# Transformer layer: relative-bias attention, then a top-2 mixture of eight experts

A Trainium2 kernel in raw Bass, and a series of changes to it. Each change is traced through the code, then its result is given.

The kernel runs attention block by block, with 512 tokens and 16 heads to a block, sorting each block's token rows by expert in DRAM, and then runs the experts over tiles of 256 rows. In the expert phase the sync engine loads rows and weights, the tensor engine transposes and multiplies, the scalar engine copies and applies Gelu and Tanh, the vector engine combines and weighs, and the GPSIMD engine adds the results into `out` by indirect DMA. Each engine has its own program, and semaphores are the only order between them. The experts' SBUF tile buffers are slices of attention's probability buffers, two or four to a kind, and every expert loop but the scatters' runs one to four tiles ahead. The first and last turns are written out with known tile numbers, and a runtime loop covers the turns between, four tiles to a turn.

## The inputs

The reference program's inputs, by name, type and shape:

~~~text
L0_attn_hidden_states: float32 [16, 512, 128]
L0_attn_Wq: float32 [128, 128]
L0_attn_bq: float32 [128]
L0_attn_Wk: float32 [128, 128]
L0_attn_bk: float32 [128]
L0_attn_Wv: float32 [128, 128]
L0_attn_bv: float32 [128]
L0_attn_Wo: float32 [128, 128]
L0_attn_bo: float32 [128]
L0_attn_rel_bias: float32 [32, 16]
L0_ffn_W1: float32 [8, 128, 512]
L0_ffn_b1: float32 [8, 512]
L0_ffn_W2: float32 [8, 512, 128]
L0_ffn_b2: float32 [8, 128]
L0_ffn_Wg: float32 [128, 8]
L0_ffn_bg: float32 [8]
~~~

## The kernel

This version passes the check below. Parts that the changes do not touch are left out, as marked.

~~~python
from contextlib import ExitStack
import numpy as np
import concourse.bass as bass
from concourse import mybir
from concourse.alu_op_type import AluOpType as ALU
F32 = mybir.dt.float32
BF16 = mybir.dt.bfloat16
F16 = mybir.dt.float16
I32 = mybir.dt.int32
U32 = mybir.dt.uint32
ACT = mybir.ActivationFunctionType
AXX = mybir.AxisListType.X
P = 128
S = 512
D = 128
H = 16
HD = D // H
T = S // P
BUCKETS = 32
FAR = 59
HALF = 64
NPARTS = 3
STACK = NPARTS * NPARTS * HD
STEPS = (S // HALF - 1) * NPARTS
ROWS1 = STACK + STEPS
ROWS2 = ROWS1 + NPARTS
UH = 8
BW = 2 * HALF - 6
B1W = P + HALF
FWD = 192
BIAS_SCALE = 16.0
LOW_SCALE = 2048.0
LEAD = 12
EPS = 1e-5
RSQRT_SEED = 1597463007.0
NEWTON = 3
LN_STEPS = 4 + 3 * NEWTON
E = 8
TOPK = 2
DFF = 512
FT = DFF // P
TILE = 2 * P
TJ = TILE // P
ROW = D + 4
ID_COL, W_COL = D, D + 1
C_IDS = 0
C_IOTA8 = C_IDS + T
C_SIGN = C_IOTA8 + E
C_BASE = C_SIGN + E
C_PADID = C_BASE + E
C_IOTA = C_PADID + TJ
DEEP = 4
class Seq:
    def __init__(self, i, p):
        self.i, self.p, self.b = i, p, 2 * i + p
    def next(self, k):
        return Seq(self.i + (self.p + k) // 2, (self.p + k) % 2)
    @property
    def known(self):
        return isinstance(self.b, int)
def layer(nc, ctx, nb, io, out):
    sb = lambda name, shape, dt: ctx.enter_context(nc.sbuf_tensor(name, shape, dt))
    pb = lambda name, shape, dt: ctx.enter_context(nc.psum_tensor(name, shape, dt))
    sem = lambda name: ctx.enter_context(nc.semaphore(name))
    dram = lambda name, shape, dt: nc.dram_tensor(name, shape, dt, kind="Internal").ap()
# ... lines 66 to 169 left out
    onehot = flat0[0:BUCKETS, at:at + S]
    spare = [pt[n][:].rearrange("p a t s -> p (a t s)") for n in range(2)]
    cut = lambda n, at, width: spare[n][:, at:at + width]
    per_expert = tokens // TILE
    few = cut(0, 0, E * per_expert).rearrange("p (e n) -> p e n", e=E)
    before = cut(0, 1024, ntiles * E).rearrange("p (n e) -> p n e", e=E)
    weighed = cut(0, 2048, ntiles * E).rearrange("p (n e) -> p n e", e=E)
    tcount = cut(0, 3072, E)
    tsum = cut(0, 3088, E)
    cnt = cut(0, 3104, E)
    one8 = cut(0, 3120, E)
    tab_e = cut(0, 3136, ntiles)
    tab_t = cut(0, 3264, ntiles)
    tab_r = cut(0, 3392, ntiles)
    gelu = [cut(1, 4 * TILE * n, 4 * TILE).rearrange("p (f n) -> p f n", f=FT) for n in range(2)]
    tanh = [cut(1, 4 * TILE * (2 + n), 4 * TILE).rearrange("p (f n) -> p f n", f=FT) for n in range(2)]
    acts = [cut(1, 4 * TILE * (4 + n), 4 * TILE).rearrange("p (f n) -> p f n", f=FT) for n in range(2)]
    xg = [cut(1, 6144 + TJ * ROW * n, TJ * ROW).rearrange("p (j r) -> p j r", j=TJ) for n in range(DEEP)]
    xgt = [cut(1, 7200 + TILE * n, TILE) for n in range(2)]
    w1t = [cut(0, 3520 + DFF * n, DFF) for n in range(2)]
    yw = [cut(0, 6912 + TJ * D * n, TJ * D).rearrange("p (j d) -> p j d", j=TJ) for n in range(2)]
    b1t = [cut(0, 7424 + DFF // 2 * n, DFF // 2)[0:NPARTS].bitcast(BF16) for n in range(2)]
    ids = [cut(0, 7936 + 4 * n, TJ).bitcast(U32) for n in range(DEEP)]
    wts = [cut(0, 7952 + 4 * n, TJ) for n in range(DEEP)]
    b1rows = vp[0][0:NPARTS].rearrange("s t h c -> s (t h c)").bitcast(BF16)
    b2rows = spare[0][0:NPARTS, 4864:4864 + E * DFF // 2].bitcast(BF16)
    hp = [s2p[n][:].rearrange("p b (f n) -> p (b f) n", n=TILE) for n in range(2)]
    xgtp = [s1p[n][:, 0:TILE] for n in range(2)]
    yp = [pvp[:, 0:TJ * D].rearrange("p (j d) -> p j d", j=TJ), misc[:, 0:TJ * D].rearrange("p (j d) -> p j d", j=TJ)]
    bias_consts_in = sem("bias_consts_in")
    consts_in = sem("consts_in")
    ones_set = sem("ones_set")
    bias_ps = sem("bias_ps")
    bias_sb = sem("bias_sb")
    bias_out = sem("bias_out")
    toep_in = sem("toep_in")
    bias_chain = sem("bias_chain")
    steps_set = sem("steps_set")
    steps_out = sem("steps_out")
# ... lines 209 to 255 left out
    table_chain = sem("table_chain")
    pads_set = sem("pads_set")
    padded = sem("padded")
    tables_set = sem("tables_set")
    xg_in = [sem(f"xg_in{n}") for n in range(DEEP)]
    meta_set = sem("meta_set")
    xgt_full = sem("xgt_full")
    xgt_set = sem("xgt_set")
    h_full = sem("h_full")
    functions_set = sem("functions_set")
    silu_set = sem("silu_set")
    acts_set = sem("acts_set")
    y_full = sem("y_full")
    y_set = sem("y_set")
    y_out = sem("y_out")
    w1_in = [sem(f"w1_in{n}") for n in range(2)]
    rows_doubled = sem("rows_doubled")
    dummy_out = sem("dummy_out")
    dispatch_started = sem("dispatch_started")
    stats_seen = sem("stats_seen")
    logits_seen = sem("logits_seen")
    split_started = sem("split_started")
    add_started = sem("add_started")
    double_started = sem("double_started")
    LAST = nb - 1
    PROLOGUE = ["xt0", "q0", "k0", "v0", "xt1", "q1", "k1", "m0"]
    SLOT = ["gate", "rank", "m_mid", "v", "xt", "q", "k", "out", "m_end", "rowst"]
    TAIL = ["gate_a", "rank_a", "out", "rowst", "gate_b", "rank_b"]
    def slot_jobs(b):
        jobs = list(SLOT)
        if b == 0:
# ... lines 287 to 294 left out
    def misc_count(seq, job):
        if not seq.known:
            return len(PROLOGUE) + len(slot_jobs(0)) + len(slot_jobs(1)) + len(SLOT) * (seq.b - 2) + SLOT.index(job) + 1
        before = len(PROLOGUE) + sum(len(slot_jobs(b)) for b in range(min(seq.b, nb)))
        return before + (TAIL if seq.b > LAST else slot_jobs(seq.b)).index(job) + 1
    def out_count(seq):
        return misc_count(seq.next(1), "out")
    def head_no(seq, h):
        return H * seq.b + h
    def slots(emit, eng):
        emit(Seq(0, 0))
        emit(Seq(0, 1))
        if nb > 4:
            with eng.Fori(1, nb // 2 - 1) as i:
                emit(Seq(i, 0))
                emit(Seq(i, 1))
        emit(Seq(nb // 2 - 1, 0))
        emit(Seq(nb // 2 - 1, 1))
    def ahead(seq, h):
        g = h + LEAD
        s = seq.next(g // H)
        return None if s.known and s.b > LAST else (s, g % H)
    def unit_buf(seq, h):
        return 2 * seq.p + h // UH
    def unit_no(seq, h):
        return 2 * seq.b + h // UH
    turns = ntiles // DEEP
    def tile_loop(emit, eng):
        emit(0)
        with eng.Fori(1, turns - 1) as m:
            emit(m)
        emit(turns - 1)
    def at_least(eng, sem_, value, from_):
        if not isinstance(from_, int) or from_ >= 0:
            eng.wait_ge(sem_, value)
    by_tile = lambda ap: ap.rearrange("(j p) r -> p j r", p=P)
    def experts_loads(sp):
        sp.wait_ge(pv_done, 4 * T * nb)
        sp.dma_start(b2rows.rearrange("s (e f) -> s e f", e=E)[:, :, 0:D], b_scr[:, E * DFF:].rearrange("s (e d) -> s e d", e=E)).then_inc(brow_in, 16)
        sp.wait_ge(pads_set, 2)
        for e in range(E):
            row = sp.value_load(tab_pad[0:1, e:e + 1], min_val=0, max_val=E * region)
            sp.dma_start(by_tile(disp[bass.ds(row, TILE)]), padrows[:]).then_inc(padded, 16)
        sp.wait_ge(brow_in, 32)
        sp.wait_ge(w_in, 32)
        sp.wait_ge(tables_set, 1)
        sp.wait_ge(padded, 16 * (E + 1))
        sp.wait_ge(dispatched, 16 * TOPK * T * nb)
        def load_tile(n, k):
            row = sp.value_load(tab_row[0:1, bass.ds(n, 1)], min_val=0, max_val=E * region)
            at_least(sp, xgt_full, n - DEEP + 1, n - DEEP)
            at_least(sp, meta_set, n - DEEP + 1, n - DEEP)
            sp.dma_start(xg[k], by_tile(disp[bass.ds(row, TILE)])).then_inc(xg_in[k], 16)
        def load_w1(n, k):
            off = sp.value_load(tab_off[0:1, bass.ds(n, 1)], min_val=0, max_val=(E - 1) * DFF)
            at_least(sp, h_full, n - 1, n - 2)
            sp.dma_start(w1t[k % 2], w1[:, bass.ds(off, DFF)]).then_inc(w1_in[k % 2], 16)
            sp.dma_start(b1t[k % 2], b1rows[:, bass.ds(off, DFF)]).then_inc(w1_in[k % 2], 16)
        for n in range(DEEP):
            load_tile(n, n)
            if n < 2:
                load_w1(n, n)
        def turn(m):
            for k in range(DEEP):
                n = DEEP * m + k
                left = ntiles - n if isinstance(n, int) else DEEP
                if left > DEEP or not isinstance(n, int):
                    load_tile(n + DEEP, k)
                if left > 2:
                    load_w1(n + 2, (k + 2) % DEEP)
        tile_loop(turn, sp)
        sp.wait_ge(y_out, 32 * ntiles)
    def experts_products(pe):
        pe.wait_ge(w_in, 32)
        pe.wait_ge(brow_in, 32)
        pe.wait_ge(bcol_set, 2)
        pe.wait_ge(tables_set, 1)
        def transpose_rows(n, k, m):
            pe.wait_ge(xg_in[k], 16 * (m + 1))
            at_least(pe, xgt_set, n - 1, n - 2)
            for j in range(TJ):
                mm = nc.tensor.transpose(xgtp[k % 2][:, P * j:P * j + P], xg[k][:, j, 0:D], ident[:])
            mm.then_inc(xgt_full, 1)
        def hidden(n, k, uses):
            pe.wait_ge(w1_in[k % 2], 32 * uses)
            pe.wait_ge(xgt_set, n + 1)
            at_least(pe, silu_set, n - 1, n - 2)
            for f in range(FT):
                nc.tensor.matmul(hp[k % 2][:, f, :], w1t[k % 2][:, P * f:P * f + P], xgt[k % 2], start=True, stop=False)
                mm = nc.tensor.matmul(hp[k % 2][:, f, :], b1t[k % 2][:, P * f:P * f + P], ones3[:], start=False, stop=True)
            mm.then_inc(h_full, 1)
        def back(n, k):
            off = pe.value_load(tab_off[0:1, bass.ds(n, 1)], min_val=0, max_val=(E - 1) * DFF)
            pe.wait_ge(acts_set, n + 1)
            at_least(pe, y_set, n - 1, n - 2)
            for j in range(TJ):
                for f in range(FT):
                    nc.tensor.matmul(yp[k % 2][:, j, :], acts[k % 2][:, f, P * j:P * j + P], w2[:, bass.ds(off + P * f, D)],
                                     start=(f == 0), stop=False)
                mm = nc.tensor.matmul(yp[k % 2][:, j, :], ones3[:, 0:P], b2rows[:, bass.ds(off, D)], start=False, stop=True)
            mm.then_inc(y_full, 1)
        for n in range(2):
            transpose_rows(n, n, 0)
        hidden(0, 0, 1)
        transpose_rows(2, 2, 0)
        hidden(1, 1, 1)
        def turn(m):
            for k in range(DEEP):
                n = DEEP * m + k
                left = ntiles - n if isinstance(n, int) else DEEP
                if left > 3:
                    transpose_rows(n + 3, (k + 3) % DEEP, m + (k + 3) // DEEP)
                if left > 2:
                    hidden(n + 2, (k + 2) % DEEP, (DEEP // 2) * m + (k + 2) // 2 + 1)
                back(n, k)
        tile_loop(turn, pe)
    def experts_functions(act):
        act.wait_ge(tables_set, 1)
        def copy_rows(n, k):
            act.wait_ge(xgt_full, n + 1)
            at_least(act, h_full, n - 1, n - 2)
            nc.scalar.copy(xgt[k % 2], xgtp[k % 2]).then_inc(xgt_set, 1)
        def functions(n, k):
            act.wait_ge(h_full, n + 1)
            at_least(act, acts_set, n - 1, n - 2)
            nc.scalar.activation(gelu[k % 2], hp[k % 2], ACT.Gelu, scale=tab_gelu[:, bass.ds(n, 1)])
            nc.scalar.activation(tanh[k % 2], hp[k % 2], ACT.Tanh, scale=tab_half[:, bass.ds(n, 1)]).then_inc(functions_set, 1)
        for n in range(2):
            copy_rows(n, n)
        functions(0, 0)
        copy_rows(2, 2)
        functions(1, 1)
        def turn(m):
            for k in range(DEEP):
                n = DEEP * m + k
                left = ntiles - n if isinstance(n, int) else DEEP
                if left > 3:
                    copy_rows(n + 3, (k + 3) % DEEP)
                if left > 2:
                    functions(n + 2, (k + 2) % DEEP)
        tile_loop(turn, act)
    def chain_on(eng, sem_, before):
        done = [0]
        def link(ins):
            done[0] += 1
            ins.then_inc(sem_, 1)
            return eng.wait_ge(sem_, before + done[0])
        return link
    def experts_vectors(dve):
        link = chain_on(dve, table_chain, 0)
        link(nc.vector.tensor_copy(tab_pad, counts[:])).then_inc(pads_set, 1)
        link(nc.vector.tensor_tensor(cnt, counts[:], numbers[:, C_BASE:C_BASE + E], ALU.subtract))
        link(nc.vector.tensor_scalar(cnt, cnt, 1.0 / TILE, None, ALU.mult))
        wide = (P, E, per_expert)
        link(nc.vector.tensor_tensor(few, numbers[:, C_IOTA:C_IOTA + per_expert].rearrange("p (o n) -> p o n", o=1).to_broadcast(wide),
# ... lines 450 to 463 left out
        link(nc.vector.tensor_scalar(tab_off, tab_e, float(DFF), None, ALU.mult))
        link(nc.vector.tensor_reduce(tab_silu, weighed[:, :, 0:E - 1], AXX, ALU.add))
        link(nc.vector.tensor_scalar(tab_gelu, tab_silu, -1.0, 1.0, ALU.mult, ALU.add))
        link(nc.vector.tensor_scalar(tab_half, tab_silu, 0.5, None, ALU.mult))
        link(nc.vector.scalar_tensor_tensor(tab_r, tab_e, float(region), tab_t, ALU.mult, ALU.add))
        link(nc.vector.tensor_scalar(tab_t, tab_r, -1.0, float(E * region), ALU.mult, ALU.add))
        link(nc.vector.tensor_tensor(tab_t, tab_t, before[:, :, E - 1], ALU.mult))
        nc.vector.tensor_tensor(tab_row, tab_r, tab_t, ALU.add).then_inc(tables_set, 1)
        def take_numbers(n, k, m):
            dve.wait_ge(xg_in[k], 16 * (m + 1))
            at_least(dve, y_out, 32 * (n - DEEP + 1), n - DEEP)
            nc.vector.tensor_copy(ids[k], xg[k][:, :, ID_COL])
            nc.vector.tensor_copy(wts[k], xg[k][:, :, W_COL]).then_inc(meta_set, 1)
        def activations(n, k):
            dve.wait_ge(functions_set, n + 1)
            nc.vector.scalar_tensor_tensor(tanh[k % 2], tanh[k % 2], tab_silu[:, bass.ds(n, 1)], hp[k % 2], ALU.add, ALU.mult).then_inc(silu_set, 1)
            dve.wait_ge(silu_set, n + 1)
            at_least(dve, y_full, n - 1, n - 2)
            nc.vector.scalar_tensor_tensor(acts[k % 2], tanh[k % 2], 0.5, gelu[k % 2], ALU.mult, ALU.add).then_inc(acts_set, 1)
        def weigh(n, k):
            dve.wait_ge(y_full, n + 1)
            at_least(dve, y_out, 32 * (n - 1), n - 2)
            for j in range(TJ):
                ins = nc.vector.tensor_scalar(yw[k % 2][:, j, :], yp[k % 2][:, j, :], wts[k][:, j:j + 1], None, ALU.mult)
            ins.then_inc(y_set, 1)
        dve.wait_ge(tables_set, 1)
        for n in range(2):
            take_numbers(n, n, 0)
        activations(0, 0)
        def turn(m):
            for k in range(DEEP):
                n = DEEP * m + k
                left = ntiles - n if isinstance(n, int) else DEEP
                if left > 1:
                    activations(n + 1, (k + 1) % DEEP)
                weigh(n, k)
                if left > 2:
                    take_numbers(n + 2, (k + 2) % DEEP, m + (k + 2) // DEEP)
        tile_loop(turn, dve)
    def experts_scatters(pool):
        pool.wait_ge(x2_out, 16 * nb)
        pool.wait_ge(dummy_out, 16)
        def turn(m):
            for k in range(DEEP):
                n = DEEP * m + k
                at_least(pool, y_out, 32 * n, n - 1)
                pool.wait_ge(y_set, n + 1).then_inc(add_started, 1)
                for j in range(TJ):
                    pool.indirect_dma_start(out, bass.IndirectOffsetOnAxis(ids[k][:, j:j + 1], 0), yw[k % 2][:, j, :], None, compute_op=ALU.add).then_inc(y_out, 16)
        tile_loop(turn, pool)
    block = ctx.enter_context(nc.Block())
    @block.sync
    def _(sp):
        for dst, src in ((rel[:], io["rel"]), (onehot, io["onehot"]), (stepmask, io["stepmask"])):
            sp.dma_start(dst, src).then_inc(bias_consts_in, 16)
        def load_x(seq):
            if not (seq.known and seq.b < 2):
                sp.wait_ge(xn_set, seq.b - 1)
            sp.dma_start(xin[seq.p][:], io["x"][bass.ds(seq.b, 1)].rearrange("o (t p) d -> p (o t) d", p=P)).then_inc(x_in[seq.p], 16)
        def store_parts(seq):
            sp.wait_ge(qk_parts, 2 * seq.b + 1)
            sp.dma_start(qk_scr[seq.p][0].rearrange("i p s -> p i s"), qparts[:]).then_inc(qk_out[0], 16)
            sp.wait_ge(qk_parts, 2 * seq.b + 2)
            sp.dma_start(qk_scr[seq.p][1].rearrange("i p s -> p i s"), kparts[:]).then_inc(qk_out[1], 16)
        def load_stack(seq, half):
            buf = 2 * seq.p + half
            if not (seq.known and seq.b < 2):
                sp.wait_ge(s2_full, 2 * (H * (seq.b - 2) + UH * (half + 1)))
            for k in range(2):
                sp.wait_ge(qk_out[k], 16 * (seq.b + 1))
            for i in range(NPARTS):
                for j in range(NPARTS):
                    r = HD * (NPARTS * i + j)
                    for dst, which, part in ((qst, 0, i), (kst, 1, j)):
                        src = qk_scr[seq.p][which, part].rearrange("(h d) s -> d h s", d=HD)
                        sp.dma_start(dst[buf][r:r + HD], src[:, UH * half:UH * half + UH, :]).then_inc(stack_in[buf], 16)
        def store_ctx(seq, g):
            sp.wait_ge(ctx_copied, 4 * seq.b + g + 1)
            sp.dma_start(ctx_scr[seq.p][g], ctxu[g % 2][:]).then_inc(ctx_out[g % 2], 16)
# ... lines 543 to 546 left out
        for dst, src in ((ident[:], io["ident"]), (wg[:], io["wg"]), (numbers[:], io["numbers"]), (order[:], io["order"]),
# ... lines 548 to 553 left out
                         (pick[:], io["pick"].rearrange("k p n -> p k n"))):
            sp.dma_start(dst, src).then_inc(consts_in, 16)
        for buf in range(4):
            sp.dma_start(kst[buf][STACK:ROWS2], io["kstatic"].rearrange("r (o s) -> r o s", o=1).to_broadcast((ROWS2 - STACK, UH, S))).then_inc(static_in, 16)
        sp.wait_ge(bias_sb, H)
        sp.dma_start(bias_scr, bias_rows).then_inc(bias_out, 16)
        for half in range(2):
            sp.wait_ge(steps_set, half + 1)
            for buf in (half, half + 2):
                sp.dma_start(qst[buf][STACK:ROWS1], steprows).then_inc(steps_out, 16)
        sp.wait_ge(bias_out, 16)
        for lo in (0, HALF):
            sp.dma_start(toep2[lo:lo + HALF], bass.AP(bias_scr.tensor, HALF - 1, [[H * S - 1, HALF], [S, H], [1, BW]])).then_inc(toep_in, 16)
        sp.dma_start(toep1, bass.AP(bias_scr.tensor, FWD + P - 1, [[H * S - 1, P], [S, H], [1, B1W]])).then_inc(toep_in, 16)
        sp.wait_ge(pads_set, 1)
        sp.dma_start(by_tile(disp[E * region:]), padrows[:]).then_inc(padded, 16)
        sp.dma_start(b1col[:], io["b1"].rearrange("e (a f) -> (e a) f", a=P // E)).then_inc(bcol_in, 16)
        sp.dma_start(b2col[:], io["b2"].rearrange("e (a d) -> (e a) d", a=P // E)).then_inc(bcol_in, 16)
        store_parts(Seq(0, 0))
        for half in range(2):
# ... lines 574 to 577 left out
        nb1, nb2 = E * DFF // P, E * D // P
        sp.dma_start(b_scr[:, 0:E * DFF].rearrange("s (p f) -> p s f", p=P), bcols[:, :, 0:nb1]).then_inc(bcol_out, 16)
        sp.dma_start(b_scr[:, E * DFF:].rearrange("s (p f) -> p s f", p=P), bcols[:, :, nb1:]).then_inc(bcol_out, 16)
        def slot(seq):
            prev, nxt, inp = seq.next(-1), seq.next(1), seq.next(2)
# ... lines 583 to 587 left out
            if not first:
                if not (seq.known and seq.b == 1):
                    sp.wait_ge(misc_free, out_count(seq.next(-2)))
                sp.dma_start(xres[:], io["x"][bass.ds(prev.b, 1)].rearrange("o (t p) d -> p (o t) d", p=P)).then_inc(xres_in, 16)
                store_ctx(prev, 2)
            if not last:
# ... lines 594 to 605 left out
        def finish_ctx(seq):
# ... lines 607 to 614 left out
            sp.wait_ge(rden_out, 16 * (seq.b + 1))
            sp.dma_start(rdenb[:], rden_scr[seq.p].rearrange("(h o j) n -> h o (j n)", j=HD, o=1).to_broadcast((H, HD, S))).then_inc(norm_in, 16)
        def store_x2(seq):
            sp.wait_ge(misc_free, out_count(seq))
            sp.dma_start(out[0:tokens].rearrange("(b t p) d -> b p t d", p=P, t=T)[bass.ds(seq.b, 1)].rearrange("o p t d -> p (o t) d"),
                         x2[:]).then_inc(x2_out, 16)
        def load_expert_weights():
            sp.wait_ge(s2_full, 2 * H * LAST)
            sp.wait_ge(bcol_out, 32)
            sp.wait_ge(pv_done, 4 * T * LAST)
            sp.dma_start(b1rows, b_scr[:, 0:E * DFF]).then_inc(brow_in, 16)
            sp.dma_start(w1.rearrange("d (e f) -> d e f", e=E), io["w1"].rearrange("e d f -> d e f")).then_inc(w_in, 16)
            sp.dma_start(w2.rearrange("f (e d) -> f e d", d=D), io["w2"].rearrange("e (t f) d -> f (e t) d", f=P)).then_inc(w_in, 16)
        slots(slot, sp)
        end = Seq(LAST // 2, LAST % 2)
        sp.wait_ge(misc_free, out_count(Seq((LAST - 1) // 2, (LAST - 1) % 2)))
        sp.dma_start(xres[:], io["x"][LAST:LAST + 1].rearrange("o (t p) d -> p (o t) d", p=P)).then_inc(xres_in, 16)
        store_ctx(end, 2)
        finish_ctx(end)
# ... lines 634 to 637 left out
    def _(pe):
        filled = [0]
        def open_misc(count):
            if not (isinstance(count, int) and count == 1):
                pe.wait_ge(misc_free, count - 1)
        def job_xt(seq, count):
            open_misc(count)
            pe.wait_ge(xn_set, seq.b + 1)
            for t in range(T):
                mm = nc.tensor.transpose(misc[:, P * t:P * t + P], xn[:, t, :], ident[:])
            mm.then_inc(misc_full, 1)
        def job_project(seq, count, w, xt_count):
            open_misc(count)
            pe.wait_ge(misc_free, xt_count)
            nc.tensor.matmul(misc[:], w[:], xnt[seq.p][:], start=True, stop=True).then_inc(misc_full, 1)
        def job_v(seq, count):
            open_misc(count)
            for t in range(T):
                mm = nc.tensor.matmul(misc[:, D * t:D * t + D], xnt[seq.p][:, P * t:P * t + P], wv[:], start=True, stop=True)
            mm.then_inc(misc_full, 1)
        def job_m(seq, half, count):
            open_misc(count)
            pe.wait_ge(s1_free, 4 * (head_no(seq, UH * half) + UH))
            nc.tensor.transpose(misc[0:UH * T, 0:P], negm[half][:], ident[:]).then_inc(misc_full, 1)
        def job_out(seq, count):
            open_misc(count)
            pe.wait_ge(ctxt_set, seq.b + 1)
            for t in range(T):
                mm = nc.tensor.matmul(misc[:, D * t:D * t + D], ctxt[:, P * t:P * t + P], wo[:], start=True, stop=True)
            mm.then_inc(misc_full, 1)
        def job_rowst(seq, count):
            open_misc(count)
            pe.wait_ge(rows_set, seq.b + 1)
            for t in range(T):
                mm = nc.tensor.transpose(misc[:, P * t:P * t + P], rows[:, t, 0, 0:D], ident[:])
            mm.then_inc(misc_full, 1)
        def job_gate(seq, count):
            open_misc(count)
            for t in range(T):
                mm = nc.tensor.matmul(misc[:, E * t:E * t + E], rowst[:, P * t:P * t + P], wg[:], start=True, stop=True)
            mm.then_inc(misc_full, 1)
        def job_rank(seq, count):
            open_misc(count)
            pe.wait_ge(chosen_set, seq.b + 1)
            for t in range(T + 1):
                dst = misc[:, E * t:E * t + E]
                for u in range(t):
                    mm = nc.tensor.matmul(dst, order[:, 1, :], chosenb[:, u, :], start=(u == 0), stop=(t == T and u == T - 1))
                if t < T:
                    mm = nc.tensor.matmul(dst, order[:, 0, :], chosenb[:, t, :], start=(t == 0), stop=True)
            mm.then_inc(misc_full, 1)
        def max_scores(seq, h, tiles):
            buf, hh = unit_buf(seq, h), h % UH
            if h % UH == 0 and tiles[0] == 0:
                uses = 18 * 16
                pe.wait_ge(stack_in[buf], uses * (seq.i + 1))
            for t in tiles:
                n = 4 * head_no(seq, h) + t
# ... lines 696 to 700 left out
                nc.tensor.matmul(s1p[t % 2][:, lo:P * t + P], pick[:, 2, :], band1[:, h, lo - P * t + HALF:],
                                 start=False, stop=True).then_inc(s1_full, 1)
        def exp_scores(seq, h, pair):
            buf, hh = unit_buf(seq, h), h % UH
            n = 2 * head_no(seq, h) + pair
            if h % UH == 0 and pair == 0:
                pe.wait_ge(m_in[buf], 16 * (seq.i + 1))
            if not (seq.known and n < 2):
                pe.wait_ge(exp_done, n - 1)
            for j in range(2):
# ... lines 711 to 713 left out
                for g in range(2):
                    q0 = P * t + HALF * g
                    w = min(BW, S - q0)
                    mm = nc.tensor.matmul(out[:, q0:q0 + w], pick[:, g, :], band2[:, h, 0:w], start=False, stop=(g == 1))
            mm.then_inc(s2_full, 1)
        def weigh_values(seq, h):
            t, par = h % 4, (h // 4) % 2
            g = 4 * seq.b + h // 4
            if t == 0:
                pe.wait_ge(exp_done, 8 * (g + 1))
                if not (seq.known and g == 0):
                    pe.wait_ge(ctx_copied, g)
            for c in range(4):
                mm = nc.tensor.matmul(pvp[32 * c:32 * c + 32, :], vp[seq.p][:, t, 4 * (h // 4) + c, :],
                                      pt[par][:, c, t, :], start=(t == 0), stop=(t == T - 1))
            mm.then_inc(pv_done, 1)
        pe.wait_ge(bias_consts_in, 48)
        banks = [s2p[0][:, 0, :], s2p[0][:, 1, :], s2p[1][:, 0, :], s2p[1][:, 1, :]]
        for h in range(H):
            if h >= 4:
                pe.wait_ge(bias_sb, h - 3)
            nc.tensor.matmul(banks[h % 4], rel[:, h:h + 1].to_broadcast((BUCKETS, P)), onehot, start=True, stop=True).then_inc(bias_ps, 1)
        pe.wait_ge(consts_in, 14 * 16)
        for n in range(2):
            s = Seq(0, n)
            k = PROLOGUE.index(f"xt{n}") + 1
            job_xt(s, k)
            job_project(s, k + 1, wq, k)
            job_project(s, k + 2, wk, k)
            if n == 0:
                job_v(s, k + 3)
        pe.wait_ge(static_in, 64)
        pe.wait_ge(steps_out, 64)
        pe.wait_ge(band_set, 1)
        for h in range(UH):
            max_scores(Seq(0, 0), h, range(T))
        job_m(Seq(0, 0), 0, len(PROLOGUE))
# ... lines 751 to 803 left out
    def _(act):
        def copy_xt(seq, count):
            act.wait_ge(misc_full, count)
            nc.scalar.copy(xnt[seq.p][:], misc[:]).then_inc(misc_free, 1)
        def copy_q(seq, count):
            act.wait_ge(misc_full, count)
            if not (seq.known and seq.b == 0):
                act.wait_ge(qk_parts, 2 * seq.b - 1)
            nc.scalar.activation(q32[:], misc[:], ACT.Identity, bias=bqs[:], scale=HD ** -0.5).then_inc(misc_free, 1)
        def copy_k(seq, count):
            act.wait_ge(misc_full, count)
            if not (seq.known and seq.b == 0):
                act.wait_ge(qk_parts, 2 * seq.b)
            nc.scalar.activation(k32[:], misc[:], ACT.Identity, bias=bk[:], scale=1.0).then_inc(misc_free, 1)
        def copy_rowst(seq, count):
            act.wait_ge(misc_full, count)
            nc.scalar.copy(rowst[:], misc[:]).then_inc(misc_free, 1)
        def gate_exponent(seq):
            act.wait_ge(gate_diff, seq.b + 1)
            nc.scalar.activation(gate_e[:], gate_d[:], ACT.Exp).then_inc(gate_exp, 1)
        def store_maxima(seq, half):
            act.wait_ge(m_parts, 2 * seq.b + half + 1)
            act.dma_start(m_scr[half].rearrange("s g n -> g s n"), mparts[half][:]).then_inc(m_out[half], 16)
        def load_maxima(seq, half):
            buf = 2 * seq.p + half
            act.wait_ge(m_out[half], 16 * (seq.b + 1))
            if not (seq.known and seq.b < 2):
                act.wait_ge(s2_full, 2 * (H * (seq.b - 2) + UH * (half + 1)))
            act.dma_start(qst[buf][ROWS1:ROWS2].rearrange("s h n -> s (h n)"),
                          m_scr[half].rearrange("s g n -> s (g n)")).then_inc(m_in[buf], 16)
        def copy_ctx(seq, g):
            n = 4 * seq.b + g
            act.wait_ge(pv_done, 4 * (n + 1))
            if not (seq.known and n < 2):
                act.wait_ge(ctx_out[g % 2], 16 * (2 * seq.b + g // 2))
            nc.scalar.copy(ctxu[g % 2][:], pvp[:]).then_inc(ctx_copied, 1)
        for h in range(H):
            act.wait_ge(bias_ps, h + 1)
            bank = s2p[h % 4 // 2][:, h % 2, :]
            nc.scalar.copy(bias_rows[:, h, :], bank).then_inc(bias_sb, 1)
# ... lines 844 to 902 left out
    def _(dve):
        def chain_of(sem_, before):
            return chain_on(dve, sem_, before)
        def measure(n, src, link):
            for t in range(T):
                ins = nc.vector.bn_stats(stats[n][:, t, :], src[:, t, :])
            link(ins).then_inc(stats_seen, 1)
            for t in range(T):
                ins = nc.vector.bn_aggr(mv[n][:, t, :], stats[n][:, t, :])
            link(ins)
        def guess(n, link):
            a, y = ln_a[n], ln_y[n]
            link(nc.vector.tensor_scalar(a[:], mv[n][:, :, 1], EPS, None, ALU.add))
            link(nc.vector.tensor_scalar(y[:].bitcast(I32), a[:].bitcast(I32), -0.5, RSQRT_SEED, ALU.mult, ALU.add))
        def newton(n, link):
            a, y, yy = ln_a[n], ln_y[n], ln_t[n]
            link(nc.vector.scalar_tensor_tensor(yy[:], y[:], -0.5, y[:], ALU.mult, ALU.mult))
            link(nc.vector.tensor_tensor(yy[:], yy[:], a[:], ALU.mult))
            link(nc.vector.scalar_tensor_tensor(y[:], yy[:], 1.5, y[:], ALU.add, ALU.mult))
        def ln1_measure(seq):
            dve.wait_ge(x_in[seq.p], 16 * (seq.i + 1))
            measure(0, xin[seq.p], chain_of(ln_chain, LN_STEPS * seq.b))
        def ln1_guess(seq):
            link = chain_of(ln_chain, LN_STEPS * seq.b + 2)
            guess(0, link)
            newton(0, link)
        def ln1_refine(seq):
            link = chain_of(ln_chain, LN_STEPS * seq.b + 7)
            for _ in range(NEWTON - 1):
                newton(0, link)
        def ln1_apply(seq):
            if not (seq.known and seq.b == 0):
                before = seq.next(-1)
                count = 1 if before.known and before.b == 0 else (
                    5 if before.known and before.b == 1 else misc_count(before.next(-2), "xt"))
                dve.wait_ge(misc_full, count)
            for t in range(T):
                ins = nc.vector.tensor_scalar(xn[:, t, :], xin[seq.p][:, t, :], mv[0][:, t, 0:1], ln_y[0][:, t:t + 1],
                                              ALU.subtract, ALU.mult)
            ins.then_inc(xn_set, 1)
        def layernorm_rows(seq):
            for stage in (ln1_measure, ln1_guess, ln1_refine, ln1_apply):
                stage(seq)
        def ln2_measure(seq, count):
            dve.wait_ge(misc_free, count)
            measure(1, x2, chain_of(ln2_chain, LN_STEPS * seq.b))
        def ln2_guess(seq):
            link = chain_of(ln2_chain, LN_STEPS * seq.b + 2)
            guess(1, link)
            newton(1, link)
        def ln2_refine(seq):
            link = chain_of(ln2_chain, LN_STEPS * seq.b + 7)
            for _ in range(NEWTON - 1):
                newton(1, link)
        def ln2_apply(seq, half):
# ... lines 958 to 962 left out
            if half:
                nc.vector.tensor_scalar(rows[:, :, :, ID_COL], numbers[:, C_IDS:C_IDS + T].rearrange("p (t o) -> p t o", o=1).to_broadcast((P, T, TOPK)),
                                        token_base[:], None, ALU.add).then_inc(rows_set, 1)
                dve.wait_ge(rows_set, seq.b + 1)
                nc.vector.tensor_scalar(token_base[:], token_base[:], float(S), None, ALU.add).then_inc(base_set, 1)
                dve.wait_ge(base_set, seq.b + 1)
        GATE_STEPS = 10
        def take_top(seq, count):
            link = chain_of(gate_chain, GATE_STEPS * seq.b)
            dve.wait_ge(misc_full, count)
            nc.vector.tensor_tensor(logits[:], misc[:, 0:T * E].rearrange("p (t e) -> p t e", t=T),
                                    bg[:].rearrange("p (o e) -> p o e", o=1).to_broadcast((P, T, E)), ALU.add).then_inc(misc_free, 1)
            dve.wait_ge(misc_free, count).then_inc(logits_seen, 1)
            for t in range(T):
# ... lines 977 to 979 left out
        def choose(seq):
# ... lines 981 to 989 left out
            both = chosen[:].rearrange("p (t c) e -> p t c e", c=TOPK)
            nc.vector.tensor_tensor(chosenb[:], both[:, :, 0, :], both[:, :, 1, :], ALU.add).then_inc(chosen_set, 1)
        def weigh_choices(seq):
            dve.wait_ge(gate_exp, seq.b + 1)
            n = GATE_STEPS * seq.b + 4
            def step(k, ins):
                ins.then_inc(gate_chain, 1)
                dve.wait_ge(gate_chain, n + k)
            step(1, nc.vector.tensor_scalar(gate_s[:], gate_e[:], 1.0, None, ALU.add))
            step(2, nc.vector.reciprocal(rows[:, :, 0, W_COL], gate_s[:]))
            step(3, nc.vector.tensor_tensor(rows[:, :, 1, W_COL], rows[:, :, 0, W_COL], gate_e[:], ALU.mult))
        def place_rows(seq, count):
            n = GATE_STEPS * seq.b + 7
            def step(k, ins):
                ins.then_inc(gate_chain, 1)
                dve.wait_ge(gate_chain, n + k)
            dve.wait_ge(misc_full, count)
            step(1, nc.vector.tensor_tensor(place[:], misc[:, 0:T * E].rearrange("p (t e) -> p t e", t=T),
                                            counts[:].rearrange("p (o e) -> p o e", o=1).to_broadcast((P, T, E)), ALU.add))
            nc.vector.tensor_tensor(counts[:], counts[:], misc[:, T * E:(T + 1) * E], ALU.add).then_inc(misc_free, 1)
            step(2, nc.vector.tensor_tensor(picked[:].rearrange("p (t c) e -> p t c e", c=TOPK), chosen[:].rearrange("p (t c) e -> p t c e", c=TOPK),
                                            place[:].rearrange("p t (o e) -> p t o e", o=1).to_broadcast((P, T, TOPK, E)), ALU.mult))
# ... lines 1012 to 1015 left out
        def add_v_bias(seq, count):
            dve.wait_ge(misc_full, count)
            if not (seq.known and seq.b < 2):
                dve.wait_ge(pv_done, 16 * (seq.b - 1))
            nc.vector.tensor_tensor(vp[seq.p][:, :, :, 0:HD], misc[:].rearrange("p (t h d) -> p t h d", t=T, h=H),
                                    bv[:].rearrange("p (o h d) -> p o h d", o=1, h=H).to_broadcast((P, T, H, HD)),
                                    ALU.add).then_inc(misc_free, 1)
        def split_m(seq, half, count):
            u = 2 * seq.b + half
            parts, src = mparts[half], misc[0:UH * T, 0:P]
            dve.wait_ge(misc_full, count)
            if not (seq.known and seq.b == 0):
                dve.wait_ge(m_out[half], 16 * seq.b)
            nc.vector.tensor_copy(parts[:, 0, :], src).then_inc(m_chain, 1)
            dve.wait_ge(m_chain, 2 * u + 1)
            nc.vector.tensor_tensor(mrest[:], src, parts[:, 0, :], ALU.subtract).then_inc(misc_free, 1)
# ... lines 1032 to 1035 left out
        def take_maxima(seq, h, tiles=range(T)):
            half = h // UH
            for t in tiles:
                dve.wait_ge(s1_full, 4 * head_no(seq, h) + t + 1)
                nc.vector.tensor_reduce(negm[half][:, (h % UH) * T + t:(h % UH) * T + t + 1], s1p[t % 2][:], AXX,
                                        ALU.max, negate=True).then_inc(s1_free, 1)
        def invert_sums(seq):
            dve.wait_ge(den_in, 16 * (seq.b + 1))
            if not (seq.known and seq.b == 0):
                dve.wait_ge(rden_out, 16 * seq.b)
            nc.vector.reciprocal(rden[:], den[:]).then_inc(rden_set, 1)
        def add_residual(seq, count):
            dve.wait_ge(misc_full, count)
            dve.wait_ge(xres_set, seq.b + 1)
            if not (seq.known and seq.b == 0):
                dve.wait_ge(x2_out, 16 * seq.b)
            nc.vector.tensor_tensor(x2[:].rearrange("p t d -> p (t d)"), misc[:], xres[:].rearrange("p t d -> p (t d)"),
                                    ALU.add).then_inc(misc_free, 1)
        chain = [0]
        def link(ins):
            chain[0] += 1
            ins.then_inc(bias_chain, 1)
            dve.wait_ge(bias_chain, chain[0])
# ... lines 1059 to 1187 left out
        def add_out_bias(seq):
            pool.wait_ge(xres_in, 16 * (seq.b + 1))
            pool.tensor_tensor(xres[:], xres[:], bo[:].rearrange("p (o d) -> p o d", o=1).to_broadcast((P, T, D)),
                               ALU.add).then_inc(xres_set, 1)
        def dispatch(seq):
            pool.wait_ge(rows_set, seq.b + 1).then_inc(double_started, 1)
            pool.tensor_copy(rows[:, :, 1, 0:D], rows[:, :, 0, 0:D]).then_inc(rows_doubled, 1)
            pool.wait_ge(rows_doubled, seq.b + 1)
            pool.wait_ge(slots_set, seq.b + 1).then_inc(dispatch_started, 1)
            for t in range(T):
                for c in range(TOPK):
                    k = TOPK * t + c
                    pool.indirect_dma_start(disp, bass.IndirectOffsetOnAxis(slot_i[:, k:k + 1], 0), rows[:, t, c, :], None).then_inc(dispatched, 16)
        def normalise(seq):
            pool.wait_ge(norm_in, 32 * (seq.b + 1))
            pool.tensor_tensor(ctxt[:], ctxt[:], rdenb[:], ALU.mult).then_inc(ctxt_set, 1)
# ... lines 1204 to 1242 left out
def buckets():
    d = np.arange(S)
    f = np.maximum(d, 1).astype(np.float32) / np.float32(16)
    large = 16 + (np.log(f) / np.float32(np.log(4.0)) * np.float32(16)).astype(np.int32)
    return np.where(d < 16, d, np.minimum(large, BUCKETS - 1))
# ... lines 1248 to 1287 left out
NAMES = {"x": "L0_attn_hidden_states", "wq": "L0_attn_Wq", "bq": "L0_attn_bq", "wk": "L0_attn_Wk", "bk": "L0_attn_bk",
         "wv": "L0_attn_Wv", "bv": "L0_attn_bv", "wo": "L0_attn_Wo", "bo": "L0_attn_bo", "rel": "L0_attn_rel_bias",
         "w1": "L0_ffn_W1", "b1": "L0_ffn_b1", "w2": "L0_ffn_W2", "b2": "L0_ffn_b2", "wg": "L0_ffn_Wg", "bg": "L0_ffn_bg"}
def build(nc, nb, io, out):
    with ExitStack() as ctx:
        layer(nc, ctx, nb, io, out)
def kernel(**inputs):
# ... lines 1295 to 1300 left out
    io = {name: nc.dram_tensor(f"in_{name}", a.shape, mybir.dt.from_np(a.dtype), kind="ExternalInput").ap()
          for name, a in arrays.items()}
    out = nc.dram_tensor("out_rows", (nb * S + TILE, D), F32, kind="ExternalOutput").ap()
# ... lines 1304 to 1307 left out
~~~

## The check

Each version is built for the chip and then run in the instruction-level simulator with its race detector on. The run must end, and the outputs must be finite and agree with the reference within bounds. A version can fail by a data race (a PSUM bank conflict among them), a semaphore race, a deadlock, NaN or inf, wrong values, a read of memory that it has not written, or a refusal by the build. The simulator fills memory that was never written with NaN and refuses most reads of bytes that still belong to an earlier tile.

## Change 1, to the kernel above

~~~diff
--- before.py
+++ after.py
@@ -186,9 +186,9 @@
     acts = [cut(1, 4 * TILE * (4 + n), 4 * TILE).rearrange("p (f n) -> p f n", f=FT) for n in range(2)]
     xg = [cut(1, 6144 + TJ * ROW * n, TJ * ROW).rearrange("p (j r) -> p j r", j=TJ) for n in range(DEEP)]
     xgt = [cut(1, 7200 + TILE * n, TILE) for n in range(2)]
-    w1t = [cut(0, 3520 + DFF * n, DFF) for n in range(2)]
+    w1t = [buf[:].rearrange("p t d -> p (t d)") for buf in xin] + [buf[:] for buf in xnt]
     yw = [cut(0, 6912 + TJ * D * n, TJ * D).rearrange("p (j d) -> p j d", j=TJ) for n in range(2)]
-    b1t = [cut(0, 7424 + DFF // 2 * n, DFF // 2)[0:NPARTS].bitcast(BF16) for n in range(2)]
+    b1t = [cut(0, 3520 + DFF // 2 * n, DFF // 2)[0:NPARTS].bitcast(BF16) for n in range(DEEP)]
     ids = [cut(0, 7936 + 4 * n, TJ).bitcast(U32) for n in range(DEEP)]
     wts = [cut(0, 7952 + 4 * n, TJ) for n in range(DEEP)]
     b1rows = vp[0][0:NPARTS].rearrange("s t h c -> s (t h c)").bitcast(BF16)
@@ -268,7 +268,7 @@
     y_full = sem("y_full")
     y_set = sem("y_set")
     y_out = sem("y_out")
-    w1_in = [sem(f"w1_in{n}") for n in range(2)]
+    w1_in = [sem(f"w1_in{n}") for n in range(DEEP)]
     rows_doubled = sem("rows_doubled")
     dummy_out = sem("dummy_out")
     dispatch_started = sem("dispatch_started")
@@ -347,12 +347,12 @@
             sp.dma_start(xg[k], by_tile(disp[bass.ds(row, TILE)])).then_inc(xg_in[k], 16)
         def load_w1(n, k):
             off = sp.value_load(tab_off[0:1, bass.ds(n, 1)], min_val=0, max_val=(E - 1) * DFF)
-            at_least(sp, h_full, n - 1, n - 2)
-            sp.dma_start(w1t[k % 2], w1[:, bass.ds(off, DFF)]).then_inc(w1_in[k % 2], 16)
-            sp.dma_start(b1t[k % 2], b1rows[:, bass.ds(off, DFF)]).then_inc(w1_in[k % 2], 16)
+            at_least(sp, h_full, n - DEEP + 1, n - DEEP)
+            sp.dma_start(w1t[k], w1[:, bass.ds(off, DFF)]).then_inc(w1_in[k], 16)
+            sp.dma_start(b1t[k], b1rows[:, bass.ds(off, DFF)]).then_inc(w1_in[k], 16)
         for n in range(DEEP):
             load_tile(n, n)
-            if n < 2:
+            if n < 3:
                 load_w1(n, n)
         def turn(m):
             for k in range(DEEP):
@@ -360,8 +360,8 @@
                 left = ntiles - n if isinstance(n, int) else DEEP
                 if left > DEEP or not isinstance(n, int):
                     load_tile(n + DEEP, k)
-                if left > 2:
-                    load_w1(n + 2, (k + 2) % DEEP)
+                if left > 3:
+                    load_w1(n + 3, (k + 3) % DEEP)
         tile_loop(turn, sp)
         sp.wait_ge(y_out, 32 * ntiles)
     def experts_products(pe):
@@ -375,13 +375,13 @@
             for j in range(TJ):
                 mm = nc.tensor.transpose(xgtp[k % 2][:, P * j:P * j + P], xg[k][:, j, 0:D], ident[:])
             mm.then_inc(xgt_full, 1)
-        def hidden(n, k, uses):
-            pe.wait_ge(w1_in[k % 2], 32 * uses)
+        def hidden(n, k, m):
+            pe.wait_ge(w1_in[k], 32 * (m + 1))
             pe.wait_ge(xgt_set, n + 1)
             at_least(pe, silu_set, n - 1, n - 2)
             for f in range(FT):
-                nc.tensor.matmul(hp[k % 2][:, f, :], w1t[k % 2][:, P * f:P * f + P], xgt[k % 2], start=True, stop=False)
-                mm = nc.tensor.matmul(hp[k % 2][:, f, :], b1t[k % 2][:, P * f:P * f + P], ones3[:], start=False, stop=True)
+                nc.tensor.matmul(hp[k % 2][:, f, :], w1t[k][:, P * f:P * f + P], xgt[k % 2], start=True, stop=False)
+                mm = nc.tensor.matmul(hp[k % 2][:, f, :], b1t[k][:, P * f:P * f + P], ones3[:], start=False, stop=True)
             mm.then_inc(h_full, 1)
         def back(n, k):
             off = pe.value_load(tab_off[0:1, bass.ds(n, 1)], min_val=0, max_val=(E - 1) * DFF)
@@ -395,9 +395,9 @@
             mm.then_inc(y_full, 1)
         for n in range(2):
             transpose_rows(n, n, 0)
-        hidden(0, 0, 1)
+        hidden(0, 0, 0)
         transpose_rows(2, 2, 0)
-        hidden(1, 1, 1)
+        hidden(1, 1, 0)
         def turn(m):
             for k in range(DEEP):
                 n = DEEP * m + k
@@ -405,7 +405,7 @@
                 if left > 3:
                     transpose_rows(n + 3, (k + 3) % DEEP, m + (k + 3) // DEEP)
                 if left > 2:
-                    hidden(n + 2, (k + 2) % DEEP, (DEEP // 2) * m + (k + 2) // 2 + 1)
+                    hidden(n + 2, (k + 2) % DEEP, m + (k + 2) // DEEP)
                 back(n, k)
         tile_loop(turn, pe)
     def experts_functions(act):
~~~

The change gives the expert weight tiles four buffers, with `w1t` in `xin` and `xnt`, four `b1t` slices and one `w1_in` semaphore each, and loads them three tiles ahead. Two things are to be checked: whether every attention access to `xin` and `xnt` is ordered before `load_w1` overwrites them, and whether each `hidden` wait on `w1_in[k]` and each `load_w1` wait on `h_full` matches its tile.

Before the first `load_w1`, `experts_loads` waits for `dispatched` at `16 * TOPK * T * nb`, eight scatters of 16 for each block. `dispatch` of the last block waits for `rows_set`, and its rows come from `x2`, which `add_residual` makes from the `misc` that `job_out` fills. For the last block that job stands in `TAIL`, which lists no xt, q, k or v job, and `open_misc` makes every job after the first wait for `misc_free` at `count - 1`. So the `job_project` and `job_v` reads of `xnt` and the `copy_xt` writes are over. `job_xt` waited for `xn_set`, which `ln1_apply` raises after reading `xin`, whose loads `ln1_measure` awaits.

One `load_w1` adds 16 + 16 to `w1_in[k]`. Tiles 0 to 2 load ahead of the loop, and `left > 3` loads tiles 3 to `ntiles - 1` once each. `m + (k + 2) // DEEP` is the tile number divided by 4, rounded down: tile 4 gets 1 and waits for 64, its buffer's second load. Tile n overwrites tile n - 4, and `h_full` at `n - DEEP + 1` counts tiles 0 to n - 4, so each reader has finished.

Verdict: it passes the check.

Result: the version passed the check.

## Change 2, to the kernel above

This one passes the check and is taken as given; a later change starts from it.

~~~diff
--- before.py
+++ after.py
@@ -182,15 +182,14 @@
     tab_t = cut(0, 3264, ntiles)
     tab_r = cut(0, 3392, ntiles)
     gelu = [cut(1, 4 * TILE * n, 4 * TILE).rearrange("p (f n) -> p f n", f=FT) for n in range(2)]
-    tanh = [cut(1, 4 * TILE * (2 + n), 4 * TILE).rearrange("p (f n) -> p f n", f=FT) for n in range(2)]
-    acts = [cut(1, 4 * TILE * (4 + n), 4 * TILE).rearrange("p (f n) -> p f n", f=FT) for n in range(2)]
-    xg = [cut(1, 6144 + TJ * ROW * n, TJ * ROW).rearrange("p (j r) -> p j r", j=TJ) for n in range(DEEP)]
-    xgt = [cut(1, 7200 + TILE * n, TILE) for n in range(2)]
-    w1t = [cut(0, 3520 + DFF * n, DFF) for n in range(2)]
-    yw = [cut(0, 6912 + TJ * D * n, TJ * D).rearrange("p (j d) -> p j d", j=TJ) for n in range(2)]
-    b1t = [cut(0, 7424 + DFF // 2 * n, DFF // 2)[0:NPARTS].bitcast(BF16) for n in range(2)]
-    ids = [cut(0, 7936 + 4 * n, TJ).bitcast(U32) for n in range(DEEP)]
-    wts = [cut(0, 7952 + 4 * n, TJ) for n in range(DEEP)]
+    acts = [cut(1, 4 * TILE * (2 + n), 4 * TILE).rearrange("p (f n) -> p f n", f=FT) for n in range(2)]
+    xg = [cut(1, 4096 + TJ * ROW * n, TJ * ROW).rearrange("p (j r) -> p j r", j=TJ) for n in range(DEEP)]
+    xgt = [cut(1, 5248 + TILE * n, TILE) for n in range(2)]
+    w1t = [cut(1, 5760 + DFF * n, DFF) for n in range(2)]
+    yw = [cut(1, 6784 + TJ * D * n, TJ * D).rearrange("p (j d) -> p j d", j=TJ) for n in range(2)]
+    ids = [cut(1, 7296 + 4 * n, TJ).bitcast(U32) for n in range(DEEP)]
+    wts = [cut(1, 7312 + 4 * n, TJ) for n in range(DEEP)]
+    b1t = [cut(1, 7328 + DFF // 2 * n, DFF // 2)[0:NPARTS].bitcast(BF16) for n in range(2)]
     b1rows = vp[0][0:NPARTS].rearrange("s t h c -> s (t h c)").bitcast(BF16)
     b2rows = spare[0][0:NPARTS, 4864:4864 + E * DFF // 2].bitcast(BF16)
     hp = [s2p[n][:].rearrange("p b (f n) -> p (b f) n", n=TILE) for n in range(2)]
@@ -350,17 +349,16 @@
             at_least(sp, h_full, n - 1, n - 2)
             sp.dma_start(w1t[k % 2], w1[:, bass.ds(off, DFF)]).then_inc(w1_in[k % 2], 16)
             sp.dma_start(b1t[k % 2], b1rows[:, bass.ds(off, DFF)]).then_inc(w1_in[k % 2], 16)
-        for n in range(DEEP):
+        for n in range(2):
             load_tile(n, n)
-            if n < 2:
-                load_w1(n, n)
+        for n in range(2):
+            load_w1(n, n)
         def turn(m):
             for k in range(DEEP):
                 n = DEEP * m + k
                 left = ntiles - n if isinstance(n, int) else DEEP
-                if left > DEEP or not isinstance(n, int):
-                    load_tile(n + DEEP, k)
                 if left > 2:
+                    load_tile(n + 2, (k + 2) % DEEP)
                     load_w1(n + 2, (k + 2) % DEEP)
         tile_loop(turn, sp)
         sp.wait_ge(y_out, 32 * ntiles)
@@ -402,11 +400,11 @@
             for k in range(DEEP):
                 n = DEEP * m + k
                 left = ntiles - n if isinstance(n, int) else DEEP
-                if left > 3:
-                    transpose_rows(n + 3, (k + 3) % DEEP, m + (k + 3) // DEEP)
                 if left > 2:
                     hidden(n + 2, (k + 2) % DEEP, (DEEP // 2) * m + (k + 2) // 2 + 1)
                 back(n, k)
+                if left > 3:
+                    transpose_rows(n + 3, (k + 3) % DEEP, m + (k + 3) // DEEP)
         tile_loop(turn, pe)
     def experts_functions(act):
         act.wait_ge(tables_set, 1)
@@ -418,20 +416,21 @@
             act.wait_ge(h_full, n + 1)
             at_least(act, acts_set, n - 1, n - 2)
             nc.scalar.activation(gelu[k % 2], hp[k % 2], ACT.Gelu, scale=tab_gelu[:, bass.ds(n, 1)])
-            nc.scalar.activation(tanh[k % 2], hp[k % 2], ACT.Tanh, scale=tab_half[:, bass.ds(n, 1)]).then_inc(functions_set, 1)
+            at_least(act, y_full, n - 1, n - 2)
+            nc.scalar.activation(acts[k % 2], hp[k % 2], ACT.Tanh, scale=tab_half[:, bass.ds(n, 1)]).then_inc(functions_set, 1)
         for n in range(2):
             copy_rows(n, n)
-        functions(0, 0)
+        for n in range(2):
+            functions(n, n)
         copy_rows(2, 2)
-        functions(1, 1)
         def turn(m):
             for k in range(DEEP):
                 n = DEEP * m + k
                 left = ntiles - n if isinstance(n, int) else DEEP
+                if left > 2:
+                    functions(n + 2, (k + 2) % DEEP)
                 if left > 3:
                     copy_rows(n + 3, (k + 3) % DEEP)
-                if left > 2:
-                    functions(n + 2, (k + 2) % DEEP)
         tile_loop(turn, act)
     def chain_on(eng, sem_, before):
         done = [0]
@@ -476,10 +475,9 @@
             nc.vector.tensor_copy(wts[k], xg[k][:, :, W_COL]).then_inc(meta_set, 1)
         def activations(n, k):
             dve.wait_ge(functions_set, n + 1)
-            nc.vector.scalar_tensor_tensor(tanh[k % 2], tanh[k % 2], tab_silu[:, bass.ds(n, 1)], hp[k % 2], ALU.add, ALU.mult).then_inc(silu_set, 1)
+            nc.vector.scalar_tensor_tensor(acts[k % 2], acts[k % 2], tab_silu[:, bass.ds(n, 1)], hp[k % 2], ALU.add, ALU.mult).then_inc(silu_set, 1)
             dve.wait_ge(silu_set, n + 1)
-            at_least(dve, y_full, n - 1, n - 2)
-            nc.vector.scalar_tensor_tensor(acts[k % 2], tanh[k % 2], 0.5, gelu[k % 2], ALU.mult, ALU.add).then_inc(acts_set, 1)
+            nc.vector.scalar_tensor_tensor(acts[k % 2], acts[k % 2], 0.5, gelu[k % 2], ALU.mult, ALU.add).then_inc(acts_set, 1)
         def weigh(n, k):
             dve.wait_ge(y_full, n + 1)
             at_least(dve, y_out, 32 * (n - 1), n - 2)
~~~

## Change 3, on top of change 1

~~~diff
--- before.py
+++ after.py
@@ -395,9 +395,9 @@
             mm.then_inc(y_full, 1)
         for n in range(2):
             transpose_rows(n, n, 0)
-        hidden(0, 0, 0)
+        hidden(0, 0, 1)
         transpose_rows(2, 2, 0)
-        hidden(1, 1, 0)
+        hidden(1, 1, 1)
         def turn(m):
             for k in range(DEEP):
                 n = DEEP * m + k
~~~

The change passes 1 instead of 0 as the third argument of the two `hidden` calls ahead of the loop in `experts_products`. Two things are to be checked: whether `w1_in[0]` and `w1_in[1]` can reach the values these calls wait for before either call has incremented `h_full`, and whether the argument agrees with the `m` that the loop's `hidden` calls pass for later uses of the same buffers.

`hidden` waits for `w1_in[k]` at `32 * (m + 1)`, so an argument of 1 asks for 64. Ahead of the loop `load_w1` has run once for each of tiles 0, 1 and 2, and one call adds 16 + 16, so `w1_in[0]` stops at 32. Its next increments come from tile 4, which SP loads in turn 0 at k = 1 as `load_w1(4, 0)`. That call first waits for `h_full` at `n - DEEP + 1`, which is 1. The only first increment of `h_full` is the last matmul of `hidden(0, 0, 1)`. PE waits for SP's tile 4 and SP waits for PE's tile 0: the circle is closed.

The loop counts from zero: tile 4 is `hidden` at m = 0, k = 2, and `m + (k + 2) // DEEP` gives it 1. The first call thus demands the count that belongs to tile 4. `hidden(1, 1, 1)` asks the same of `w1_in[1]` but stands behind the first call and is never reached. `functions(0, 0)` waits for `h_full`, so the scalar, vector and GPSIMD engines stop behind it.

Verdict: it deadlocks.

Result: the version deadlocked.

~~~text
DeadlockException: Deadlock detected!
simulate(): machine quiescent with 16 timeline(s) still parked — deadlock:
  core 0 I-10209: parked on SemWait { wait: SyncWait { sync_type: semaphore, id: 183, ant_name: Some("y_set"), wait_mode: sem_ge_imm, wait_value: Some(1), wait_reg: None }, receive_overhead_ns: 8 }
  core 0 I-10408: parked on SemWait { wait: SyncWait { sync_type: semaphore, id: 178, ant_name: Some("h_full"), wait_mode: sem_ge_imm, wait_value: Some(1), wait_reg: None }, receive_overhead_ns: 0 }
  core 0 I-5174: parked on SemWait { wait: SyncWait { sync_type: semaphore, id: 185, ant_name: Some("w1_in0"), wait_mode: sem_ge_imm, wait_value: Some(64), wait_reg: None }, receive_overhead_ns: 12 }
[cut]
~~~

## Change 4, on top of change 2

~~~diff
--- before.py
+++ after.py
@@ -393,9 +393,9 @@
             mm.then_inc(y_full, 1)
         for n in range(2):
             transpose_rows(n, n, 0)
-        hidden(0, 0, 1)
+        for n in range(2):
+            hidden(n, n, 1)
         transpose_rows(2, 2, 0)
-        hidden(1, 1, 1)
         def turn(m):
             for k in range(DEEP):
                 n = DEEP * m + k
@@ -730,7 +730,7 @@
         for h in range(H):
             if h >= 4:
                 pe.wait_ge(bias_sb, h - 3)
-            nc.tensor.matmul(banks[h % 4], rel[:, h:h + 1].to_broadcast((BUCKETS, P)), onehot, start=True, stop=True).then_inc(bias_ps, 1)
+            nc.tensor.matmul(banks[h % 4], rel[:, h:h + 1].to_broadcast((BUCKETS, P)), onehot[:], start=True, stop=True).then_inc(bias_ps, 1)
         pe.wait_ge(consts_in, 14 * 16)
         for n in range(2):
             s = Seq(0, n)
~~~

The change issues `hidden` for tiles 0 and 1 before `transpose_rows(2, 2, 0)`, and writes `onehot[:]` for `onehot` in the bias matmul. Two things are to be checked: whether every wait in `hidden(1, 1, 1)` can be met with the transpose of tile 2 not yet issued, and whether `onehot[:]` names the same elements as the access pattern `onehot`.

`hidden(1, 1, 1)` waits for `w1_in[1]` at 32, for `xgt_set` at 2, and not for `silu_set`, since n - 2 is negative. SP issues `load_w1(1, 1)` ahead of its turns with no wait. The two `copy_rows` calls ahead of `functions` need only transposes 0 and 1, which stand before both `hidden` calls. `hidden` writes `hp[0]` and `hp[1]`, so the calls share no output. Behind them, `transpose_rows(2, 2, 0)` waits for `xgt_set` at 1 and for `xg_in[2]`, and `load_tile(2, 2)` opens SP's first turn without a wait. ACT runs `functions` for both tiles before `copy_rows(2, 2)`, which is the order in which PE now supplies them.

`onehot` is `flat0[0:BUCKETS, at:at + S]`, a pattern of 32 partitions and 512 columns. `[:]` takes the whole leading dimension and leaves the other alone, as `out[0:tokens]` indexes one dimension of a larger pattern. The operand has the same start, shape and bytes, and `pe.wait_ge(bias_consts_in, 48)` covers all three loads of 16 that fill the constants.

Verdict: it passes the check.

Result: the version passed the check.

## Change 5, on top of change 1

~~~diff
--- before.py
+++ after.py
@@ -375,8 +375,8 @@
             for j in range(TJ):
                 mm = nc.tensor.transpose(xgtp[k % 2][:, P * j:P * j + P], xg[k][:, j, 0:D], ident[:])
             mm.then_inc(xgt_full, 1)
-        def hidden(n, k, m):
-            pe.wait_ge(w1_in[k], 32 * (m + 1))
+        def hidden(n, k, uses):
+            pe.wait_ge(w1_in[k % 2], 32 * uses)
             pe.wait_ge(xgt_set, n + 1)
             at_least(pe, silu_set, n - 1, n - 2)
             for f in range(FT):
~~~

The change makes `hidden` wait for `w1_in[k % 2]` to reach `32 * uses` instead of `w1_in[k]` to reach `32 * (m + 1)`; its callers are unchanged. Two things are to be checked: whether the values the callers pass as `uses` make the wait cover the loads of the tile about to be read, and whether `w1_in[k % 2]` is the semaphore that the loads of `w1t[k]` and `b1t[k]` increment.

The callers pass a use number that starts at 0. Both calls ahead of the loop pass 0, and in turn 0 so do tiles 2 and 3, through `m + (k + 2) // DEEP`. `32 * uses` is then 0, a wait that always holds. Tiles 0 to 2 are ordered another way: before each `hidden`, PE has waited in `transpose_rows` for `xg_in` of the next tile, whose 16-engine load SP issued after those weights. By the Trainium skill's page "DMA: Bandwidth & Descriptors", a semaphore increment lands only after every earlier write from its DMA engine.

`load_w1` raises `w1_in[k]` for `w1t[k]`, but tile 3 asks `w1_in[1]`, which belongs to `w1t[1]`. Its weights are in `w1t[3]`, which is `xnt[1]`. In SP's turn 0, `load_tile(4, 0)` comes before `load_w1(3, 3)`, so the `xg_in[0]` at 32 that `transpose_rows(4, 0, 1)` awaits says nothing about that later load. `xgt_set` at 4 and `silu_set` at 2 do not follow from it either. The first matmul of tile 3 reads `xnt[1]` while the load may still be writing it: a data race.

Verdict: it fails with a data race.

Result: the version failed with a data race.

~~~text
RaceCondition: Single-core race (core 0)
READ(xnt1) without proper synchronization with prior op WRITE(xnt1) that updates w1_in3 to 16, but this READ only waited on w1_in3 >= 0. The prior op is SDMA packets on HWDGE queue of SP (qSPDynamicHW) engines 0,1,2,3,4,5,6,7,8,9,10,11,12,13,14,15 (#841 on engine 0).
Prior Instruction I-901 :  SP DMACopy out=[dt.float32@xnt1_set:[[512, 128], [1, 512]]] in=[dt.float32@stacks_set:R[SP_tmp_899][[16384, 128], [1, 512]]] queue=qSPDynamicHW mode=Copy oob_is_err=True cce_op=AluOpType.bypass single_packet=False ant_dge_precooked=False  update:S[w1_in3]+=16
[cut]
~~~
